# A change to a kernel

A Trainium2 kernel in raw Bass. Each change is traced through the code before it is run; then its result is given, and at the end why.

## The inputs

The reference program's inputs, by name, type and shape:

~~~text
x: float32 [3327, 512]
adj: int32 [3327, 3327]
L0_gnn_w_self: float32 [512, 512]
L0_gnn_w_neigh: float32 [512, 512]
L1_gnn_W: float32 [512, 512]
L1_gnn_a: float32 [256, 1]
L2_gnn_W_lin: float32 [512, 512]
L2_gnn_attn_w: float32 [128]
L3_gnn_W_self: float32 [512, 512]
L3_gnn_b_self: float32 [512]
L3_gnn_W_nb: float32 [512, 512]
L3_gnn_b_nb: float32 [512]
L3_gnn_W_comb: float32 [1024, 512]
L3_gnn_b_comb: float32 [512]
~~~

## The kernel

This version passes the check below. Parts that the changes do not touch are left out, as marked.

~~~python
import concourse.bass as bass
from concourse import mybir
from contextlib import ExitStack
P = 128
N, D = 3327, 512
T = (N + P - 1) // P
NP = T * P
TAIL = N - (T - 1) * P
SPLIT = 120
K = D // P
HALF = NP // 2
CT = 4
# ... lines 13 to 22 left out
U8 = mybir.dt.uint8
# ... lines 24 to 26 left out
AX = mybir.AxisListType
class Chain:
    def __init__(self, eng, sem, per_step=0, step=0):
        self.eng, self.sem, self.at, self.per, self.n = eng, sem, step * per_step, per_step, 0
# ... lines 31 to 38 left out
def in_pairs(n, body):
    for t in range(n):
        body(t, t % 2)
def in_fours(n, body):
    for s in range(n):
        body(s, s % 4)
def skewed(body):
    for j in range(-2, T + 1):
        body(j, j % 2)
def nodes(a, t, lo=0, hi=P):
    n0 = 2 * P * (t // 2) + t % 2
    return a[n0 + 2 * lo:min(n0 + 2 * hi - 1, N):2]
def exists(t):
    return 0 <= t < T
class Layer0Inputs:
    def __init__(self, nc, ctx, x, adj, w):
        def sb(name, shape, dt=F32):
            return ctx.enter_context(nc.sbuf_tensor("l0_" + name, shape, dt, side="right"))
        def sem(name):
            return ctx.enter_context(nc.semaphore("l0_" + name))
        self.x, self.adj, self.w = x, adj, w
        self.rows = [sb(f"rows{i}", [P, HALF], I32) for i in range(2)]
        self.x0row = sb("x0row", [P, NP])
# ... lines 62 to 67 stand in the diff
        self.folds_stored = sem("folds_stored")
        self.rows_in = [sem(f"rows_in{i}") for i in range(2)]
        self.x_in = [sem(f"x_in{i}") for i in range(2)]
    def load(self, sp):
        for hf in range(2):
            width = HALF if hf == 0 else N - HALF
            sp.dma_start(self.rows[hf][:, 0:width],
                         nodes(self.adj, 0)[:, hf * HALF:hf * HALF + width]).then_inc(self.rows_in[hf], 16)
        sp.dma_start(self.xin[0][:], nodes(self.x, 0)).then_inc(self.x_in[0], 16)
        sp.dma_start(self.w1[:], self.w["L1_gnn_W"].rearrange("(k p) c -> p k c", p=P)).then_inc(self.consts_in, 16)
        sp.dma_start(self.avec[:], self.w["L1_gnn_a"].rearrange("a b -> (a b)").partition_broadcast(P)
                     ).then_inc(self.consts_in, 16)
def weights_block(nc, w, scr, ident, ones, first, done_with):
    with ExitStack() as ctx:
        def sb(name, shape, dt=F32):
            return ctx.enter_context(nc.sbuf_tensor("w_" + name, shape, dt))
        def sem(name):
            done_with.append(nc.alloc_semaphore("w_" + name))
            return done_with[-1]
        folded = ["L3_gnn_W_self", "L3_gnn_W_nb"]
        turned = ["L0_gnn_w_self", "L2_gnn_W_lin"]
        names = folded + turned
        src = {n: sb(n, [P, K, D]) for n in names}
        trans = {n: first.w0 if n == "L0_gnn_w_self" else sb(n + "_t", [P, K, D]) for n in names}
        wneigh = sb("wneigh", [P, K, D])
        comb = sb("comb", [P, 2 * K, D])
        fold = [sb(f"fold{i}", [P, K, D]) for i in range(2)]
        bcol = sb("bcol", [P, 2, K])
        bwide = sb("bwide", [P, 2 * K, P])
        bcomb = sb("bcomb", [P, D])
# ... lines 98 to 103 stand in the diff
        loaded, consts, matrix_done, bank_read, chain = (
            sem("loaded"), sem("consts"), sem("matrix_done"), sem("bank_read"), sem("chain"))
# ... lines 106 to 112 stand in the diff
        block = ctx.enter_context(nc.Block())
        @block.sync
        def _(sp):
            def rows(ap):
                return ap.rearrange("(k p) c -> p k c", p=P)
            w_comb = rows(w["L3_gnn_W_comb"])
            for i, n in enumerate(folded):
                sp.dma_start(src[n][:], rows(w[n])).then_inc(mat_in[n], 16)
                sp.dma_start(comb[:, i * K:(i + 1) * K, :], w_comb[:, i * K:(i + 1) * K, :]).then_inc(comb_in[i], 16)
            for n in turned:
                sp.dma_start(src[n][:], rows(w[n])).then_inc(mat_in[n], 16)
            sp.dma_start(wneigh[:], rows(w["L0_gnn_w_neigh"])).then_inc(loaded, 16)
            sp.dma_start(bcomb[:], w["L3_gnn_b_comb"].partition_broadcast(P)).then_inc(loaded, 16)
            with nc.allow_non_contiguous_dma("two bias vectors laid over partitions"):
                sp.dma_start(bcol[:, 0, :], w["L3_gnn_b_self"].rearrange("(k p) -> p k", p=P)).then_inc(bcol_in, 16)
                sp.dma_start(bcol[:, 1, :], w["L3_gnn_b_nb"].rearrange("(k p) -> p k", p=P)).then_inc(bcol_in, 16)
            first.load(sp)
            for i in range(2):
                sp.wait_ge(bank_read, 2 * K * (i + 1))
                sp.dma_start(scr["fold"][i], fold[i][:]).then_inc(stored, 16)
            sp.wait_ge(bank_read, 6 * K)
            sp.dma_start(scr["w2t"], trans["L2_gnn_W_lin"][:]).then_inc(stored, 16)
            sp.wait_ge(bank_read, 6 * K + 1)
            sp.dma_start(scr["bias"], bias[:]).then_inc(stored, 16)
        @block.scalar
        def _(act):
            tail = (T - 1) * P
            x0_in = w["x"][0:tail, 0:1].rearrange("(t p) a -> p (t a)", p=P)
            with nc.allow_non_contiguous_dma("the first column of x, a row of it to a partition"):
# ... lines 142 to 145 left out
            for c in range(NCH):
                w0 = chunk_tiles(c) * P
                act.wait_ge(x0_done, c + 1)
                nc.scalar.copy(first.x0row[:, c * CW:c * CW + w0], px0[c % 2][:, 0:w0]).then_inc(first.x0_in, 1)
        @block.gpsimd
        def _(pool):
            pc = Chain(pool, pool_chain)
# ... lines 153 to 157 left out
            for i in range(2):
                last = nc.gpsimd.tensor_copy(bwide[:, i * K:(i + 1) * K, :],
                                             bcol[:, i, :].unsqueeze(2).to_broadcast([P, K, P]))
            last.then_inc(wide_ready, 1)
        @block.tensor
        def _(pe):
            pe.wait_ge(consts, 1)
            m = 0
            def turn(n, m):
                pe.wait_ge(mat_in[n], 16)
                for k in range(K):
                    if m >= 2:
                        pe.wait_ge(bank_read, m - 1)
                    for o in range(K):
                        last = nc.tensor.transpose(ps[m % 2][:, o * P:(o + 1) * P],
# ... lines 173 to 176 left out
            def fold_in(i, m):
                pe.wait_ge(bank_read, m)
                pe.wait_ge(comb_in[i], 16)
                for f in range(K):
                    if f >= 2:
                        pe.wait_ge(bank_read, m - 1)
                    for c in range(K):
                        last = nc.tensor.matmul(ps[m % 2][:], trans[folded[i]][:, c, f * P:(f + 1) * P],
# ... lines 185 to 188 left out
            def x0_rows():
                pe.wait_ge(x0col_in, 3 * 16)
                for c in range(NCH):
                    if c >= 2:
                        pe.wait_ge(first.x0_in, c - 1)
                    for i in range(chunk_tiles(c)):
                        t = c * CT + i
                        last = nc.tensor.matmul(px0[c % 2][:, i * P:(i + 1) * P], x0col[:, t:t + 1].to_broadcast([P, P]),
# ... lines 197 to 205 left out
            for c in range(2 * K):
                last = nc.tensor.matmul(ps[m % 2][:], bwide[:, c, :], comb[:, c, :],
# ... lines 208 to 210 left out
            pe.wait_ge(bank_read, m - 1)
            pe.wait_ge(diag_ready, 1)
            nc.tensor.matmul(ps[m % 2][:], ones[:], ndiag[:].rearrange("p k c -> p (k c)"),
                             start=True, stop=True).then_inc(matrix_done, 1)
        @block.vector
        def _(dve):
            link = Chain(dve, chain)
            nc.vector.memset(x0col[:, T - 1:T], 0.0).then_inc(x0col_zero, 1)
            outs = [trans[folded[0]], fold[0], trans[folded[1]], fold[1], trans[turned[0]], trans[turned[1]]]
            m = 0
            for dst in outs:
                for k in range(K):
                    dve.wait_ge(matrix_done, m + 1)
                    nc.vector.tensor_copy(dst[:, k, :], ps[m % 2][:]).then_inc(bank_read, 1)
                    m += 1
            dve.wait_ge(loaded, 16 * n_loads)
            link(nc.vector.reduce_sum(nsum[:], wneigh[:], AX.X))
            for k in range(K):
                last = nc.vector.tensor_scalar(ndiag[:, k, :], ident[:], nsum[:, k:k + 1], None, ALU.mult)
            last.then_inc(diag_ready, 1)
            dve.wait_ge(matrix_done, m + 1)
            nc.vector.tensor_tensor(bias[:], ps[m % 2][:], bcomb[:], ALU.add).then_inc(bank_read, 1)
# ... lines 233 to 238 stand in the diff
        def sb(name, shape, dt=F32):
            return ctx.enter_context(nc.sbuf_tensor("l0_" + name, shape, dt))
        def pb(name, shape, dt=F32):
# ... lines 242 to 251 stand in the diff
        xs, xsum = sb("xs", [P, K, T]), sb("xsum", [P, K])
        s2 = [sb(f"s2_{i}", [P, 2]) for i in range(2)]
        deg2 = [sb(f"deg2_{i}", [P, 2]) for i in range(2)]
        s1 = [sb(f"s1_{i}", [P, 1]) for i in range(2)]
        s = sb("s_i", [P, 1])
        st = sb("st", [P, 6])
        spacer = sb("spacer", [P, 1])
        mv = sb("mv", [P, 2])
        ve = sb("ve", [P, 1])
# ... lines 261 to 270 stand in the diff
            sem("s_ready"), sem("y_read"), sem("res_done"), sem("var_ready"), sem("std_ready"), sem("x1_ready"))
        s_guarded = sem("s_guarded")
        px1_done, x1T_ready, h_done, h_ready = sem("px1_done"), sem("x1T_ready"), sem("h_done"), sem("h_ready")
        rows_free = [sem(f"rows_free{i}") for i in range(2)]
        x1_stored = [sem(f"x1_stored{i}") for i in range(2)]
        xsum_ready, hmean_done, rstd_ready = sem("xsum_ready"), sem("hmean_done"), sem("rstd_ready")
        ones_set = sem("ones_set")
        x1_t = scr["x1"].rearrange("(t p) c -> t p c", p=P)
        cols16 = adjT[:].rearrange("p b i two -> p b (i two)").bitcast(U16)
        block = ctx.enter_context(nc.Block())
        @block.sync
        def _(sp):
            def body(t, b):
                if t == 0:
                    return
                for hf in range(2):
                    if hf == 1 and t >= 2:
                        features(t - 1, 1 - b)
                    width = HALF if hf == 0 else N - HALF
                    at = slice(hf * HALF, hf * HALF + width)
                    sp.wait_ge(rows_free[hf], 2 * t)
                    if t == T - 1:
                        sp.wait_ge(last_pad, hf + 1)
                        for lo, hi in ((0, SPLIT), (SPLIT, TAIL)):
                            sp.dma_start(rows[hf][lo:hi, 0:width],
                                         nodes(adj, t, lo, hi)[:, at]).then_inc(rows_in[hf], 16)
                    else:
                        sp.dma_start(rows[hf][:, 0:width], nodes(adj, t)[:, at]).then_inc(rows_in[hf], 16)
                columns(t - 1, 1 - b)
            def columns(t, b):
                sp.wait_ge(conv_done, 2 * t + 2)
                if t == 0:
                    sp.wait_ge(first.folds_stored, 4 * 16)
                sp.dma_start_transpose(cols16[:, :, t * P:(t + 1) * P], rows8[b][:].bitcast(U16)).then_inc(cols_in[b], 16)
            def features(t, b):
                if warm(t):
                    sp.wait_ge(res_done, t - 1)
                if t == T - 1:
                    sp.wait_ge(last_pad, 3)
                    for lo, hi in ((0, SPLIT), (SPLIT, TAIL)):
                        sp.dma_start(xin[b][lo:hi, :], nodes(x, t, lo, hi)).then_inc(x_in[b], 16)
                else:
                    sp.dma_start(xin[b][:], nodes(x, t)).then_inc(x_in[b], 16)
# ... lines 314 to 319 left out
        def _(pool):
            nc.gpsimd.memset(rows[1][:, HALF - 1:HALF], 0).then_inc(pads_zero, 1)
            pool.wait_ge(first.folds_stored, 4 * 16)
# ... lines 323 to 335 left out
            def body(j, b):
                if exists(j + 1):
                    degrees(j + 1, 1 - b)
                if exists(j - 1):
# ... lines 340 to 344 left out
        def _(pe):
            pe.wait_ge(consts_in, 32)
            def transpose0(t, b):
                pe.wait_ge(x_in[b], 8 * (t - b) + 16 + (16 if t == T - 1 else 0))
                if not (t == 0):
                    pe.wait_ge(xT_ready, t)
                for k in range(K):
                    last = nc.tensor.transpose(p_x[:, k * P:(k + 1) * P], xin[b][:, k * P:(k + 1) * P], ident[:])
                last.then_inc(px_done, 1)
            def project0(t):
                pe.wait_ge(xT_ready, t + 1)
                if not (t == 0):
                    pe.wait_ge(y_read, t)
                for k in range(K):
                    last = nc.tensor.matmul(p_y[:], xT[:, k, :], w0[:, k, :], start=(k == 0), stop=(k == K - 1))
                last.then_inc(y_done, 1)
            def transpose1(t, b):
                pe.wait_ge(x1_ready, t + 1)
                if not (t == 0):
                    pe.wait_ge(x1T_ready, t)
                for k in range(K):
                    last = nc.tensor.transpose(p_x1[:, k * P:(k + 1) * P], x1[b][:, k * P:(k + 1) * P], ident[:])
                last.then_inc(px1_done, 1)
            def project1(t):
                pe.wait_ge(x1T_ready, t + 1)
# ... lines 370 to 376 stand in the diff
                    project0(j)
                if exists(j - 1):
                    transpose1(j - 1, 1 - b)
                if exists(j + 1):
                    transpose0(j + 1, 1 - b)
                if exists(j - 1):
                    project1(j - 1)
            skewed(body)
            pe.wait_ge(xsum_ready, 1)
            for k in range(K):
                last = nc.tensor.matmul(p_y[:], xsum[:, k:k + 1].to_broadcast([P, P]), w1[:, k, :],
                                        start=(k == 0), stop=(k == K - 1))
            last.then_inc(hmean_done, 1)
        @block.scalar
        def _(act):
            def convert(t, b, hf):
                edge = 16 if t == T - 1 else 0
                act.wait_ge(rows_in[hf], 16 * t + 16 + edge)
                if warm(t):
                    act.wait_ge(cols_in[b], 8 * (t - b))
                elif t == 0 and hf == 0:
                    act.wait_ge(pads_zero, 1)
                if hf == 0 and warm(t):
                    act.wait_ge(s_ready, t - 1)
                nc.scalar.activation(rows8[b][:, hf * HALF:(hf + 1) * HALF], rows[hf][:], ACT.Copy,
                                     accum_out=deg2[b][:, hf:hf + 1]).then_inc(conv_done, 1)
            def release(t, hf):
                act.wait_ge(conv_done, 2 * t + hf + 1)
                act.sem_inc(rows_free[hf], 1)
            def turned0(t):
                act.wait_ge(px_done, t + 1)
                if not (t == 0):
                    act.wait_ge(y_done, t)
                nc.scalar.copy(xT[:].rearrange("p k c -> p (k c)"), p_x[:]).then_inc(xT_ready, 1)
            def turned1(t):
                act.wait_ge(px1_done, t + 1)
                if not (t == 0):
                    act.wait_ge(h_done, t)
                for k in range(K):
                    last = nc.scalar.activation(x1T[:, k, :], p_x1[:, k * P:(k + 1) * P], ACT.Copy,
                                                accum_out=xs[:, k, t:t + 1])
                last.then_inc(x1T_ready, 1)
            def root(t):
                act.wait_ge(var_ready, t + 1)
# ... lines 421 to 426 stand in the diff
                    convert(j + 2, b, 0)
                    release(j + 2, 0)
                if exists(j - 1):
                    turned1(j - 1)
                if exists(j + 2):
                    convert(j + 2, b, 1)
                    release(j + 2, 1)
                if exists(j + 1):
                    turned0(j + 1)
                if exists(j):
                    root(j)
                if exists(j - 1):
                    projected(j - 1)
            skewed(body)
            act.wait_ge(hmean_done, 1)
            nc.scalar.mul(hmean[:], p_y[:], 1.0 / N)
        @block.vector
        def _(dve):
            def sums(t, b, hf):
                edge = 16 if t == T - 1 else 0
                dve.wait_ge(rows_in[hf], 16 * t + 16 + edge)
                if hf == 0 and warm(t):
                    dve.wait_ge(s_ready, t - 1)
                if t == 0:
                    dve.wait_ge(pads_zero, 1)
                    dve.wait_ge(x0_in, NCH)
                if t > 0 or hf > 0:
                    dve.wait_ge(sum_done, 2 * t + hf)
                nc.vector.scalar_tensor_tensor(
                    out=prod[:, 0:HALF], in0=rows[hf][:], scalar=1.0, in1=x0row[:, hf * HALF:(hf + 1) * HALF],
                    op0=ALU.mult, op1=ALU.mult, accum_out=s2[b][:, hf:hf + 1]).then_inc(sum_done, 1)
                dve.wait_ge(sum_done, 2 * t + hf + 1)
                dve.sem_inc(rows_free[hf], 1)
# ... lines 460 to 477 stand in the diff
                    dve.wait_ge(x1_stored[b], 8 * (t - b))
                    dve.wait_ge(px1_done, t - 1)
                dve.wait_ge(s_ready, t + 1)
                nc.vector.scalar_tensor_tensor(out=s[:], in0=degree[:, bass.ds(t, 1)], scalar=1.0, in1=s1[b][:],
# ... lines 482 to 488 stand in the diff
                dve.wait_ge(y_read, t + 1)
                nc.vector.scalar_tensor_tensor(out=res[:], in0=res[:], scalar=0.0, in1=xin[b][:],
                                               op0=ALU.max, op1=ALU.add).then_inc(res_done, 1)
                dve.wait_ge(res_done, t + 1)
                link(nc.vector.bn_stats(st[:], res[:]))
                nc.vector.memset(spacer[:], 0.0)
                link(nc.vector.bn_aggr(mv[:], st[:]))
                nc.vector.tensor_scalar(ve[:], mv[:, 1:2], EPS, None, ALU.add).then_inc(var_ready, 1)
                link.done()
            def scale(t, b):
                res = x1[b]
                dve.wait_ge(std_ready, t + 1)
                nc.vector.reciprocal(rstd[:], sd[:]).then_inc(rstd_ready, 1)
                dve.wait_ge(rstd_ready, t + 1)
                nc.vector.tensor_scalar(x1[b][:], res[:], mv[:, 0:1], rstd[:], ALU.subtract,
                                        ALU.mult).then_inc(x1_ready, 1)
# ... lines 505 to 512 stand in the diff
                    sums(j + 2, b, 1)
                if exists(j):
                    scale(j, b)
                if j == T - 3:
                    nc.vector.memset(xin[1][96:P, :], 0.0).then_inc(last_pad, 1)
                if j == T - 1:
# ... lines 519 to 525 stand in the diff
        self.ident, self.h, self.scores, self.extra, self.mean = ident, h, scores, extra, mean
        self.rho_rows = rho_rows
        self.x_in_t = x_old.rearrange("(t p) c -> t p c", p=P)
        self.x_out_t = x_new.rearrange("(t p) c -> t p c", p=P)
        self.parts = [(i, min(P, H * T - i)) for i in range(0, H * T, P)]
        sb, sem = self.sb, self.sem
        self.Bj, self.qj, self.rho = sb("Bj", [P, T, H]), sb("qj", [P, T, H]), sb("rho", [P, H, T])
        self.smax, self.smax_all = sb("smax", [P, H]), sb("smax_all", [P, H])
        self.rden = sb("rden", [P, CT, H])
        self.xin = [sb(f"xin{i}", [P, D]) for i in range(2)]
        self.z, self.rl = sb("z", [P, D]), sb("rl", [P, D])
        self.e = sb("e", [P, D]) if mean is not None else None
        self.mone, self.mhalf, self.epsc = sb("mone", [P, 1]), sb("mhalf", [P, 1]), sb("epsc", [P, 1])
        self.sm, self.nm, self.ss, self.var, self.rstd, self.shift = (
            sb(n, [P, 1]) for n in ("sm", "nm", "ss", "var", "rstd", "shift"))
        (self.smax_ready, self.smax_all_ready, self.args_ready, self.exps_ready, self.rhoT_done,
         self.rhoT_out, self.rho_stored, self.hB_ready, self.chain, self.const_ready) = (
            sem(n) for n in ("smax_ready", "smax_all_ready", "args_ready", "exps_ready", "rhoT_done",
                             "rhoT_out", "rho_stored", "hB_ready", "chain", "const_ready"))
        self.hB0_ready = sem("hB0_ready")
        self.x_in = [sem(f"x_in{i}") for i in range(2)]
        self.x_out = [sem(f"x_out{i}") for i in range(2)]
        (self.den_ready, self.rden_ready, self.z_ready, self.elu_ready, self.sum_ready, self.r_ready,
# ... lines 549 to 551 left out
    def sb(self, name, shape, dt=F32):
        return self.ctx.enter_context(self.nc.sbuf_tensor(self.tag + name, shape, dt))
    def sem(self, name):
        return self.ctx.enter_context(self.nc.semaphore(self.tag + name))
    def vector_factors(self, dve):
        nc, H, scores = self.nc, self.H, self.scores
        link = Chain(dve, self.chain)
        sj, si = scores[:, :, H:2 * H], scores[:, :, 0:H]
# ... lines 560 to 562 left out
        nc.vector.reduce_max(self.smax[:], sj.rearrange("p t h -> p h t"), AX.X).then_inc(self.smax_ready, 1)
        dve.wait_ge(self.smax_all_ready, 1)
        top = self.smax_all[:].unsqueeze(1).to_broadcast([P, T, H])
        nc.vector.tensor_tensor(si, si, top, ALU.add)
        link(nc.vector.tensor_tensor(sj, sj, top, ALU.subtract))
        nc.vector.tensor_scalar(si, si, 1.0 - SLOPE, 60.0, ALU.mult, ALU.min)
# ... lines 569 to 587 left out
    def scalar_exps(self, act):
        nc, H, scores = self.nc, self.H, self.scores
        act.wait_ge(self.args_ready, 1)
        nc.scalar.activation(self.qj[:], scores[:, :, H:2 * H], ACT.Exp, scale=SLOPE - 1.0).then_inc(self.exps_ready, 1)
        nc.scalar.activation(self.rho[:].rearrange("p h t -> p t h"), scores[:, :, 0:H], ACT.Exp).then_inc(self.exps_ready, 1)
        nc.scalar.activation(self.Bj[:], scores[:, :, H:2 * H], ACT.Exp).then_inc(self.exps_ready, 1)
# ... lines 594 to 599 left out
    def vector_scale(self, dve):
        h = self.h
        self.nc.vector.tensor_tensor(h[:, :, 0, :], h[:, :, 0, :], self.Bj[:, :, 0:1].to_broadcast([P, T, self.d + 1]),
                                     ALU.mult).then_inc(self.hB0_ready, 1)
# ... lines 604 to 611 left out
    def pool_denominators(self, pool, att, c, at, width):
        nc, H, d = self.nc, self.H, self.d
        den = att[:, 0:width, :, d]
        nc.gpsimd.tensor_tensor(den, den, self.extra[:, bass.ds(at, width)].unsqueeze(2).to_broadcast([P, width, H]),
                                ALU.add).then_inc(self.den_ready, 1)
        pool.wait_ge(self.den_ready, c + 1)
        nc.gpsimd.tensor_tensor(self.rden[:, 0:width, :], den,
                                self.mone[:].unsqueeze(2).to_broadcast([P, width, H]),
                                ALU.pow).then_inc(self.rden_ready, 1)
        pool.wait_ge(self.rden_ready, c + 1)
    def pool_tile(self, pool, att, n, i):
        nc, H, d, z, e, rl = self.nc, self.H, self.d, self.z, self.e, self.rl
        b = n % 2
        x = self.xin[b]
        if not (n == 0):
            pool.wait_ge(self.tile_done, n)
        ins = nc.gpsimd.tensor_tensor(z[:].rearrange("p (h d) -> p h d", d=d), att[:, i, :, 0:d],
                                      self.rden[:, i, :].unsqueeze(2).to_broadcast([P, H, d]), ALU.mult)
        if self.mean is not None:
            nc.gpsimd.tensor_tensor(e[:], self.mean[:], self.extra[:, bass.ds(n, 1)].to_broadcast([P, D]),
                                    ALU.mult).then_inc(self.z_ready, 1)
# ... lines 633 to 646 left out
    def scalar_tile(self, act, n, i=0):
        nc, z, e, rl = self.nc, self.z, self.e, self.rl
        b = n % 2
        x = self.xin[b]
# ... lines 651 to 677 left out
class Projection2:
    STORED = AT1[-2]
    def __init__(self, nc, ctx, layer1, free_bank, attn_w, w2t, ident, h, scores):
        self.nc, self.layer1, self.ident, self.h, self.scores = nc, layer1, ident, h, scores
        self.H, self.d, self.attn_w, self.w2t, self.x_t = 8, 64, attn_w, w2t, layer1.x_out_t
        def sb(name, shape):
            return ctx.enter_context(nc.sbuf_tensor("p2_" + name, shape, F32))
        def pb(name):
            return ctx.enter_context(nc.psum_tensor("p2_" + name, [P, D], F32))
        def sem(name):
            return ctx.enter_context(nc.semaphore("p2_" + name))
        self.w2, self.avec, self.prod = sb("w2", [P, K, D]), sb("avec", [P, 2 * self.d]), sb("prod", [P, 2 * D])
        self.xin = [sb(f"xin{i}", [P, D]) for i in range(2)]
        self.xT = [sb(f"xT{i}", [P, K, P]) for i in range(2)]
        self.p_x, self.p_h = [free_bank, pb("px1")], [pb("ph0"), pb("ph1")]
        self.consts_in, self.px_done, self.xT_ready, self.h_done, self.h_ready, self.prod_ready, self.score_done = (
            sem(n) for n in ("consts_in", "px_done", "xT_ready", "h_done", "h_ready", "prod_ready", "score_done"))
        self.x_in = [sem(f"x_in{i}") for i in range(2)]
    def sync_consts(self, sp):
        sp.dma_start(self.w2[:], self.w2t).then_inc(self.consts_in, 16)
        sp.dma_start(self.avec[:], self.attn_w.partition_broadcast(P)).then_inc(self.consts_in, 16)
    def sync(self, sp):
        def load(t, b):
            if warm(t):
                sp.wait_ge(self.px_done, t - 1)
            sp.dma_start(self.xin[b][:], self.x_t[t]).then_inc(self.x_in[b], 16)
# ... lines 704 to 712 left out
    def tensor(self, pe):
        nc, p_x, p_h, xin, xT = self.nc, self.p_x, self.p_h, self.xin, self.xT
        pe.wait_ge(self.consts_in, 32)
        def transposes(t, b):
# ... lines 717 to 719 left out
            for k in range(K):
                last = nc.tensor.transpose(p_x[b][:, k * P:(k + 1) * P], xin[b][:, k * P:(k + 1) * P], self.ident[:])
            last.then_inc(self.px_done, 1)
        def project(t, b):
            pe.wait_ge(self.xT_ready, t + 1)
            if not (t < 2):
                pe.wait_ge(self.h_ready, t - 1)
            for k in range(K):
                last = nc.tensor.matmul(p_h[b][:], xT[b][:, k, :], self.w2[:, k, :], start=(k == 0), stop=(k == K - 1))
# ... lines 729 to 735 left out
    def vector(self, dve):
        nc, H, d, h, prod = self.nc, self.H, self.d, self.h, self.prod
        nc.vector.memset(h[:, :, :, d:d + 1], 1.0)
        def head_scores(t):
            dve.wait_ge(self.h_ready, t + 1)
            for k in range(2):
                nc.vector.tensor_tensor(prod[:, k * D:(k + 1) * D].rearrange("p (h d) -> p h d", d=d), h[:, t, :, 0:d],
                                        self.avec[:, k * d:(k + 1) * d].unsqueeze(1).to_broadcast([P, H, d]),
                                        ALU.mult).then_inc(self.prod_ready, 1)
            dve.wait_ge(self.prod_ready, 2 * t + 2)
            nc.vector.reduce_sum(self.scores[:, t, 0:2 * H], prod[:].rearrange("p (h d) -> p h d", d=d),
                                 AX.X).then_inc(self.score_done, 1)
            dve.wait_ge(self.score_done, t + 1)
        def copy_h(t, b):
            dve.wait_ge(self.h_done, t + 1)
            nc.vector.tensor_copy(h[:, t, :, 0:d],
                                  self.p_h[b][:].rearrange("p (h d) -> p h d", d=d)).then_inc(self.h_ready, 1)
        def body(t, b):
# ... lines 754 to 757 left out
            if warm(t):
                head_scores(t - 2)
            if not (t == 0):
                copy_h(t - 1, 1 - b)
        dve.wait_ge(self.consts_in, 32)
        in_pairs(T, body)
        copy_h(T - 1, 1)
        head_scores(T - 2)
        head_scores(T - 1)
def attention1_block(nc, scr, ident, adjT, h, h_next, scores, empty, hmean, attn_w):
    H, d = 4, 128
    W = 4
    banks = [(0, 3), (3, 1)]
    with ExitStack() as ctx:
        A = Attention(nc, ctx, "a1_", H, scr["x1"], scr["x2"], scr["rho"], ident, h, scores, empty, hmean)
# ... lines 773 to 780 left out
        P2 = Projection2(nc, ctx, A, p_rho, attn_w, scr["w2t"], ident, h_next, scores)
# ... lines 782 to 800 left out
        def _(dve):
# ... lines 802 to 805 left out
            for c in range(NCH):
                w, i0 = SIZE1[c] * P, AT1[c] * P
                for head in range(H):
                    dve.wait_ge(rho_in[head % 2], 32 * c + 16 * (head // 2) + 16)
                    for j in range(T):
                        n = T * (H * c + head) + j
                        dve.wait_ge(w_free, n + 1)
                        nc.vector.scalar_tensor_tensor(
                            out=wgt[n % W][:, 0:w], in0=rho_b[head % 2][:, 0:w], scalar=A.qj[:, j, head:head + 1],
                            in1=adjT[:, j // 2, i0:i0 + w, j % 2], op0=ALU.max, op1=ALU.mult).then_inc(w_ready, 1)
# ... lines 816 to 849 left out
        def _(act):
            A.scalar_exps(act)
            A.scalar_scale(act)
            for c in range(NCH):
                for head in range(H):
                    act.wait_ge(w_free, W + T * (H * c + head + 1))
                    for m, (i0, cnt) in enumerate(banks):
                        cnt = min(i0 + cnt, SIZE1[c]) - i0
                        if cnt > 0:
                            last = nc.scalar.copy(att[c % 2][:, i0:i0 + cnt, head, :],
# ... lines 860 to 866 left out
class Factors2:
    def __init__(self, nc, ctx, H, ident, scores, rho_rows, rows):
        self.nc, self.H, self.ident, self.scores, self.rho_rows = nc, H, ident, scores, rho_rows
        self.parts = [(i, min(P, H * T - i)) for i in range(0, H * T, P)]
        def sb(name, shape):
            return ctx.enter_context(nc.sbuf_tensor("f2_" + name, shape, F32))
        def sem(name):
            return ctx.enter_context(nc.semaphore("f2_" + name))
        self.Bj, self.qj, self.rho = sb("Bj", [P, T, H]), sb("qj", [P, T, H]), sb("rho", [P, H, T])
        self.smax, self.smax_all = sb("smax", [P, H]), sb("smax_all", [P, H])
        self.rows = rows
        (self.smax_ready, self.smax_all_ready, self.args_ready, self.exps_ready, self.rhoT_done, self.rhoT_out,
         self.rho_stored, self.chain) = (
            sem(n) for n in ("smax_ready", "smax_all_ready", "args_ready", "exps_ready", "rhoT_done", "rhoT_out",
                             "rho_stored", "chain"))
    def vector(self, dve, bank):
        nc, H, scores = self.nc, self.H, self.scores
        sj, si = scores[:, :, H:2 * H], scores[:, :, 0:H]
        nc.vector.reduce_max(self.smax[:], sj.rearrange("p t h -> p h t"), AX.X).then_inc(self.smax_ready, 1)
        dve.wait_ge(self.smax_all_ready, 1)
        top = self.smax_all[:].unsqueeze(1).to_broadcast([P, T, H])
        nc.vector.tensor_tensor(si, si, top, ALU.add).then_inc(self.chain, 1)
        nc.vector.tensor_tensor(sj, sj, top, ALU.subtract).then_inc(self.chain, 1)
        dve.wait_ge(self.chain, 2)
        nc.vector.tensor_scalar(si, si, 1.0 - SLOPE, 60.0, ALU.mult, ALU.min).then_inc(self.args_ready, 1)
        nc.vector.tensor_scalar(sj, sj, -75.0, None, ALU.max).then_inc(self.args_ready, 1)
        for i, (r0, n) in enumerate(self.parts):
            dve.wait_ge(self.rhoT_done, len(self.parts))
            nc.vector.tensor_copy(self.rows[0:n, i * P:(i + 1) * P],
# ... lines 896 to 904 left out
    def sync(self, sp):
        sp.wait_ge(self.rhoT_out, len(self.parts))
        for i, (r0, n) in enumerate(self.parts):
            sp.dma_start(self.rho_rows[r0:r0 + n, :], self.rows[0:n, i * P:(i + 1) * P]).then_inc(self.rho_stored, 16)
        sp.wait_ge(self.rho_stored, 16 * len(self.parts))
    def scalar(self, act):
        nc, H, scores = self.nc, self.H, self.scores
        act.wait_ge(self.args_ready, 2)
        nc.scalar.activation(self.rho[:].rearrange("p h t -> p t h"), scores[:, :, 0:H], ACT.Exp).then_inc(self.exps_ready, 1)
        nc.scalar.activation(self.Bj[:], scores[:, :, H:2 * H], ACT.Exp).then_inc(self.exps_ready, 1)
        nc.scalar.activation(self.qj[:], scores[:, :, H:2 * H], ACT.Exp, scale=SLOPE - 1.0).then_inc(self.exps_ready, 1)
# ... lines 916 to 919 left out
def attention2_block(nc, scr, ident, adjT, h, scores, padrow, w_nb, w_nb_in):
    H, d = 8, 64
# ... lines 922 to 927 left out
    with ExitStack() as ctx:
        def sb(name, shape, dt=F32):
            return ctx.enter_context(nc.sbuf_tensor("a2_" + name, shape, dt))
        def sem(name):
            return ctx.enter_context(nc.semaphore("a2_" + name))
        turned = sb("turned", [P, 3, HT, 32])
        F = Factors2(nc, ctx, H, ident, scores, scr["rho"], turned[:].rearrange("p k t c -> p (k t c)"))
# ... lines 935 to 951 left out
        xin = [rho_b[0][:, i * D:(i + 1) * D] for i in range(2)]
# ... lines 953 to 964 left out
        (consts_in, px_done, xT_ready, zmm_done, z_ready) = (
            sem(n) for n in ("consts_in", "px_done", "xT_ready", "zmm_done", "z_ready"))
# ... lines 967 to 977 left out
        def _(sp):
            F.sync(sp)
            by_head = scr["rho"].rearrange("(h t) p -> h (t p)", h=H)
            for u in range(U):
# ... lines 982 to 993 left out
                if u == U - 2:
                    for b in range(2):
                        sp.wait_ge(ln_out[b], 16 * ((HT + 1 - b) // 2))
                    sp.dma_start(w_self[:], scr["fold"][0]).then_inc(consts_in, 16)
                    sp.dma_start(bias, scr["bias"]).then_inc(consts_in, 16)
# ... lines 999 to 1003 left out
            for t in range(2):
                sp.dma_start(xin[t], x3_t[t]).then_inc(z_in[t], 16)
# ... lines 1006 to 1008 left out
            for t in range(2, T + 2):
                if t < HT:
                    sp.wait_ge(px_done, t - 1)
                    sp.dma_start(xin[t % 2], x3_t[t]).then_inc(z_in[t % 2], 16)
# ... lines 1013 to 1019 left out
        def _(dve):
# ... lines 1021 to 1023 left out
            nc.vector.tensor_tensor(h[:, :, 0, :], h[:, :, 0, :], F.Bj[:, :, 0:1].to_broadcast([P, T, d + 1]),
                                    ALU.mult).then_inc(hB0_ready, 1)
# ... lines 1026 to 1039 left out
            for u in range(U):
                half, head = u // H, u % H
                dve.wait_ge(rho_in[u % 2], 16 * (u // 2) + 16)
                for j in range(T):
# ... lines 1044 to 1046 left out
                    nc.vector.scalar_tensor_tensor(
                        out=wgt[:, n % W, :], in0=rho_b[u % 2][:], scalar=F.qj[:, j, head:head + 1],
                        in1=adjT[:, j // 2, half * FD:(half + 1) * FD, j % 2], op0=ALU.max, op1=ALU.mult).then_inc(w_ready, 1)
# ... lines 1050 to 1058 left out
            def add_bias(t):
                if t == 0:
                    dve.wait_ge(consts_in, 32)
# ... lines 1062 to 1065 left out
            for k in range(HT):
# ... lines 1067 to 1076 left out
                nc.vector.tensor_scalar(nm_b[:, k:k + 1], mv[:, k, 0:1], -1.0, None, ALU.mult).then_inc(tail_var, 1)
# ... lines 1078 to 1082 left out
        def _(pe):
            F.tensor(pe, bank)
            for u in range(U):
                head = u % H
                for j in range(T):
# ... lines 1088 to 1097 left out
                    weights = [h[:, j, head, 0:32], h[:, j, head, 32:64], h[:, j, head, d:d + 1].to_broadcast([P, 32])]
# ... lines 1099 to 1105 left out
            def transposes(t):
# ... lines 1107 to 1112 left out
                row = xin[t % 2] if t < HT else xr[:, t - HT, :]
# ... lines 1114 to 1116 left out
            def project_z(t):
                if t == 0:
                    pe.wait_ge(consts_in, 32)
# ... lines 1120 to 1150 left out
        def _(act):
# ... lines 1152 to 1191 left out
            def turned_x(t):
# ... lines 1193 to 1196 left out
                nc.scalar.copy(xT[t % 2].rearrange("p k c -> p (k c)"), p_x[t % 2][:]).then_inc(xT_ready, 1)
# ... lines 1198 to 1217 left out
def layer3_block(nc, out, scr, ident, adjT, degree, c2, w_nb, w_nb_in):
    with ExitStack() as ctx:
        def sem(name):
            return ctx.enter_context(nc.semaphore("l3_" + name))
# ... lines 1222 to 1227 left out
        with c2:
# ... lines 1229 to 1250 left out
            def _(act):
                def high(t, b):
                    act.wait_ge(ymm_done, t + 1)
                    nc.scalar.copy(parts[:, t, 0, :], p_y[b][:]).then_inc(hi_ready, 1)
# ... lines 1255 to 1262 left out
        def sb(name, shape, dt=F32):
            return ctx.enter_context(nc.sbuf_tensor("l3_" + name, shape, dt))
        C = 4
        cols = [sb(f"cols{i}", [P, CW], F32R) for i in range(C)]
        xin = [sb(f"xres{i}", [P, D]) for i in range(2)]
# ... lines 1268 to 1274 left out
        cols_ready, cols_free, sum_done, chain, acc_read, var_ready, rstd_ready, o_ready, chain0, res_ready = (
            sem("cols_ready"), sem("cols_free"), sem("sum_done"), sem("chain"), sem("acc_read"),
# ... lines 1277 to 1282 left out
        def _(sp):
            def load(t, b):
                if warm(t):
                    sp.wait_ge(o_out[b], 8 * (t - b))
                sp.dma_start(xin[b][:], x_t[t]).then_inc(in_[b], 16)
# ... lines 1288 to 1305 left out
        def _(act):
            act.sem_inc(cols_free, C)
            def group(g, gb):
                w = chunk_tiles(g) * P
                def convert(j, b):
                    b = (b + T * gb) % C
                    act.wait_ge(cols_free, T * g + j + 1)
                    nc.scalar.copy(cols[b][:, 0:w],
# ... lines 1314 to 1318 left out
        def _(pe):
            def group(g, gb):
                def step(j, b):
                    b = (b + T * gb) % C
                    first, end = j == 0, j == T - 1
                    if first and warm(g):
                        pe.wait_ge(acc_read, CT * (g - 1))
                    pe.wait_ge(cols_ready, T * g + j + 1)
                    for i in range(chunk_tiles(g)):
                        for k in range(2):
                            last = nc.tensor.matmul(acc[gb][i][:], cols[b][:, i * P:(i + 1) * P],
                                                    parts[:, bass.ds(j, 1), k, :].rearrange("p a c -> p (a c)"),
                                                    start=first and k == 0, stop=end and k == 1)
# ... lines 1332 to 1345 left out
        def _(dve):
# ... lines 1347 to 1353 left out
            def tile(t, b, sums):
                link = Chain(dve, chain, 2, t)
                dve.wait_ge(in_[b], 16 * (t - b) + 32)
                nc.vector.scalar_tensor_tensor(out=zin[b][:], in0=sums[:], scalar=rdeg[:, bass.ds(t, 1)], in1=zin[b][:],
                                               op0=ALU.mult, op1=ALU.add).then_inc(acc_read, 1)
                dve.wait_ge(acc_read, t + 1)
                nc.vector.scalar_tensor_tensor(out=xin[b][:], in0=zin[b][:], scalar=0.0, in1=xin[b][:],
                                               op0=ALU.max, op1=ALU.add).then_inc(res_ready, 1)
                dve.wait_ge(res_ready, t + 1)
                link(nc.vector.bn_stats(st[:], xin[b][:]))
# ... lines 1364 to 1367 left out
                nc.vector.tensor_scalar(zin[b][:], xin[b][:], mv[:, 0:1], rstd[:], ALU.subtract,
                                        ALU.mult).then_inc(o_ready, 1)
# ... lines 1370 to 1372 left out
def build(nc, w, out):
# ... lines 1374 to 1376 left out
    scr = {"w2t": dram("w2t", [P, K, D]), "fold": dram("fold", [2, P, K, D]),
           "bias": dram("bias_all", [P, D]),
           "x1": dram("x1", [NP, D]), "x2": dram("x2", [NP, D]),
           "x3": dram("x3", [NP, D]), "att": dram("att", [NP, D]), "z": dram("z", [NP, D]), "x3T": dram("x3T", [T, P, K, P]),
           "rho": dram("rho", [8 * T, P])}
    with ExitStack() as ctx:
        def sb(name, shape, dt=F32):
            return ctx.enter_context(nc.sbuf_tensor(name, shape, dt))
# ... lines 1385 to 1387 left out
        first = Layer0Inputs(nc, inputs0, x, adj, w)
        done_with = []
        zeroed = nc.alloc_semaphore("pad_zeroed")
        weights_block(nc, w, scr, ident, ones, first, done_with)
# ... lines 1392 to 1394 left out
        adjT = sb("adjT", [P, T // 2, NP, 2], U8)
        with ExitStack() as c2:
            hbuf = c2.enter_context(nc.sbuf_tensor("hbuf", [P, T * (D + 8)], F32))
            scores = c2.enter_context(nc.sbuf_tensor("scores", [P, T, 16], F32))
# ... lines 1399 to 1401 left out
            hmean = c4.enter_context(nc.sbuf_tensor("hmean", [P, D], F32))
            layer0_block(nc, x, adj, first, scr, ident, adjT, h1, scores, degree, hmean, ones)
# ... lines 1404 to 1406 left out
            attention1_block(nc, scr, ident, adjT, h1, h2, scores, empty, hmean, w["L2_gnn_attn_w"])
# ... lines 1408 to 1411 left out
            attention2_block(nc, scr, ident, adjT, h2, scores, padrow, w_nb, w_nb_in)
# ... lines 1413 to 1439 left out
~~~

## The check

Each version is built for the chip and then run in the instruction-level simulator with its race detector on. The run must end, and the outputs must be finite and agree with the reference within bounds. A version can fail by a data race, a semaphore race, a deadlock, NaN or inf, wrong values, a read of memory that it has not written, or a refusal by the build. The simulator fills memory that was never written with NaN and refuses most reads of bytes that still belong to an earlier tile.

## Change 1, to the kernel above

~~~diff
--- before.py
+++ after.py
@@ -62,6 +62,7 @@
         self.w0 = sb("w0", [P, K, D])
         self.w1 = sb("w1", [P, K, D])
         self.avec = sb("avec", [P, D // 2])
+        self.w1a = sb("w1a", [P, K, 8])
         self.nrow = sb("nrow", [P, D])
         self.xin = [sb(f"xin{i}", [P, D]) for i in range(2)]
         self.consts_in, self.x0_in = sem("consts_in"), sem("x0_in")
@@ -98,6 +99,7 @@
         bias = sb("bias", [P, D])
         nsum = sb("nsum", [P, K])
         ndiag = sb("ndiag", [P, K, P])
+        prod = sb("prod", [P, 2, 2, 4, P])
         x0col = sb("x0col", [P, T])
         ps = [ctx.enter_context(nc.psum_tensor(f"w_ps{i}", [P, D], F32)) for i in range(2)]
         px0 = [ctx.enter_context(nc.psum_tensor(f"w_px0_{i}", [P, CW], F32)) for i in range(2)]
@@ -106,7 +108,7 @@
         x0col_zero, x0col_in, x0_done = sem("x0col_zero"), sem("x0col_in"), sem("x0_done")
         stored, bcol_in = first.folds_stored, sem("bcol_in")
         wide_ready, diag_ready = sem("wide_ready"), sem("diag_ready")
-        pool_chain = sem("pool_chain")
+        pool_chain, prod_ready = sem("pool_chain"), sem("prod_ready")
         mat_in = {n: sem(f"{n}_in") for n in names}
         comb_in = [sem(f"comb_in{i}") for i in range(2)]
         n_loads = 2
@@ -233,6 +235,16 @@
             m += 1
             dve.wait_ge(matrix_done, m + 1)
             nc.vector.tensor_copy(first.nrow[:], ps[m % 2][:]).then_inc(bank_read, 1)
+            dve.wait_ge(first.consts_in, 32)
+            for k in range(K):
+                for i in range(2):
+                    nc.vector.tensor_tensor(prod[:, k % 2, i, :, :], first.w1[:, k, :].rearrange("p (h d) -> p h d", d=P),
+                                            first.avec[:, i * P:(i + 1) * P].unsqueeze(1).to_broadcast([P, 4, P]),
+                                            ALU.mult).then_inc(prod_ready, 1)
+                dve.wait_ge(prod_ready, 3 * k + 2)
+                nc.vector.reduce_sum(first.w1a[:, k, :].rearrange("p (i h) -> p i h", h=4), prod[:, k % 2, :, :, :],
+                                     AX.X).then_inc(prod_ready, 1)
+                dve.wait_ge(prod_ready, 3 * k + 3)
 def layer0_block(nc, x, adj, first, scr, ident, adjT, h, scores, degree, hmean, ones):
     H, d = 4, 128
     with ExitStack() as ctx:
@@ -242,10 +254,10 @@
             return ctx.enter_context(nc.psum_tensor("l0_" + name, shape, dt))
         def sem(name):
             return ctx.enter_context(nc.semaphore("l0_" + name))
-        rows, x0row, w0, w1, avec, nrow, xin = (
-            first.rows, first.x0row, first.w0, first.w1, first.avec, first.nrow, first.xin)
+        rows, x0row, w0, w1, nrow, xin = (
+            first.rows, first.x0row, first.w0, first.w1, first.nrow, first.xin)
         consts_in, x0_in, rows_in, x_in = first.consts_in, first.x0_in, first.rows_in, first.x_in
-        rows8 = [sb(f"rows8_{i}", [P, NP], U8) for i in range(2)]
+        rows8 = [sb(f"rows8_{i}", [P, NP], U8) for i in range(1)] * 2
         xT = sb("xT", [P, K, P])
         x1 = [sb(f"x1{i}", [P, D]) for i in range(2)]
         x1T = sb("x1T", [P, K, P])
@@ -261,10 +273,11 @@
         sd = sb("sd", [P, 1])
         rstd = sb("rstd", [P, 1])
         p_x, p_y, p_x1, p_h = pb("px", [P, D]), pb("py", [P, D]), pb("px1", [P, D]), pb("ph", [P, D])
-        prod = pb("prod", [P, 4 * D])
+        prod = sb("prod", [P, HALF], BF16)
+        p_s = pb("ps", [P, 2 * H])[:]
         sum_done, score_done = sem("sum_done"), sem("score_done")
         pads_zero, last_pad = sem("pads_zero"), sem("last_pad")
-        chain, prods_ready = sem("chain"), sem("prods_ready")
+        chain = sem("chain")
         conv_done, cols_in = sem("conv_done"), [sem(f"cols_in{i}") for i in range(2)]
         px_done, xT_ready, y_done = sem("px_done"), sem("xT_ready"), sem("y_done")
         s_ready, y_read, res_done, var_ready, std_ready, x1_ready = (
@@ -370,7 +383,11 @@
                 if not (t == 0):
                     pe.wait_ge(h_ready, t)
                 for k in range(K):
-                    last = nc.tensor.matmul(p_h[:], x1T[:, k, :], w1[:, k, :], start=(k == 0), stop=(k == K - 1))
+                    nc.tensor.matmul(p_h[:], x1T[:, k, :], w1[:, k, :], start=(k == 0), stop=(k == K - 1))
+                if t > 0:
+                    pe.wait_ge(score_done, t)
+                for k in range(K):
+                    last = nc.tensor.matmul(p_s, x1T[:, k, :], first.w1a[:, k, :], start=(k == 0), stop=(k == K - 1))
                 last.then_inc(h_done, 1)
             def body(j, b):
                 if exists(j):
@@ -421,6 +438,7 @@
                 nc.scalar.activation(sd[:], ve[:], ACT.Sqrt).then_inc(std_ready, 1)
             def projected(t):
                 act.wait_ge(h_done, t + 1)
+                nc.scalar.copy(scores[:, t, 0:2 * H], p_s).then_inc(score_done, 1)
                 nc.scalar.copy(h[:, t, :, 0:d], p_h[:].rearrange("p (h d) -> p h d", d=d)).then_inc(h_ready, 1)
             def body(j, b):
                 if exists(j + 2):
@@ -460,18 +478,7 @@
                 if t == T - 2:
                     dve.wait_ge(conv_done, 2 * t + hf + 1)
                     nc.vector.memset(rows[hf][96:P, :], 0).then_inc(last_pad, 1)
-            def head_scores(t):
-                dve.wait_ge(h_ready, t + 1)
-                for k in range(2):
-                    nc.vector.tensor_tensor(prod[:, k * D:(k + 1) * D].rearrange("p (h d) -> p h d", d=d), h[:, t, :, 0:d],
-                                            avec[:, k * d:(k + 1) * d].unsqueeze(1).to_broadcast([P, H, d]),
-                                            ALU.mult).then_inc(prods_ready, 1)
-                dve.wait_ge(prods_ready, 2 * t + 2)
-                nc.vector.reduce_sum(scores[:, t, 0:2 * H], prod[:, 0:2 * D].rearrange("p (h d) -> p h d", d=d),
-                                     AX.X).then_inc(score_done, 1)
-                dve.wait_ge(score_done, t + 1)
             def norm(t, b):
-                first = t == 0
                 link = Chain(dve, chain, 2, t)
                 res = x1[b]
                 if warm(t):
@@ -482,7 +489,7 @@
                                                op0=ALU.min, op1=ALU.mult).then_inc(s_guarded, 1)
                 dve.wait_ge(s_guarded, t + 1)
                 dve.wait_ge(y_done, t + 1)
-                if first:
+                if t == 0:
                     dve.wait_ge(consts_in, 32)
                 nc.vector.scalar_tensor_tensor(out=res[:], in0=nrow[:], scalar=s[:], in1=p_y[:],
                                                op0=ALU.mult, op1=ALU.add).then_inc(y_read, 1)
@@ -505,8 +512,6 @@
             def body(j, b):
                 if exists(j + 2):
                     sums(j + 2, b, 0)
-                if exists(j - 2):
-                    head_scores(j - 2)
                 if exists(j):
                     norm(j, b)
                 if exists(j + 2):
@@ -519,7 +524,6 @@
                     dve.wait_ge(x1T_ready, T)
                     nc.vector.reduce_sum(xsum[:], xs[:], AX.X).then_inc(xsum_ready, 1)
             skewed(body)
-            head_scores(T - 1)
 class Attention:
     def __init__(self, nc, ctx, tag, H, x_old, x_new, rho_rows, ident, h, scores, extra, mean):
         self.nc, self.ctx, self.tag, self.H, self.d = nc, ctx, tag, H, D // H
~~~

### Trace

1. The diff in order.
 - Layer0Inputs gains `w1a` [P, 4, 8] fp32, 128 bytes per partition.
 - weights_block gains `prod` [P, 2, 2, 4, P], 8192 bytes, and the semaphore `prod_ready`.
 - The Vector stream of weights_block gains a loop that fills `first.w1a`.
 - layer0_block drops the name `avec`, and `rows8` becomes one buffer listed twice: `for i in range(1)] * 2`.
 - `prod` moves from four PSUM banks to SBUF as [P, HALF] BF16. PSUM gains `p_s` [P, 8]. `prods_ready` goes.
 - project1 adds four matmuls into `p_s` behind a `score_done` wait.
 - `projected` adds a copy from `p_s` to `scores`.
 - `head_scores` and its calls go, and `first` in norm becomes `t == 0`.

2. Constants: T = 26, NP = 3328, HALF = 1664, K = 4. SBUF in layer 0: `rows8` gives back 3328 bytes, `prod` takes 1664 x 2 = 3328, and `w1a` takes 128, so the net is +128. The visible large tensors are adjT 86528, hbuf 54080, scores 1664, hmean 2048, the inputs 50304 (rows 13312, x0row 13312, w0 and w1 16384, avec 1024, nrow 2048, xin 4096, w1a 128) and layer 0 about 15500. That makes about 210,100, plus ident and ones where those are 512 each, against about 208 KiB = 212,992 by the Trainium skill's SBUF page. The exact total rests on left-out allocations, but nothing printed puts it over. weights_block holds roughly 165 KiB including its inputs, without adjT, so 8 KiB more fits. PSUM falls from eight banks to five.

3. The w1a loop. At k = 0, two products raise `prod_ready` to 2, the wait is 3*0+2 = 2, the reduce makes it 3, and the next wait is 3. At k = 1: 5, then 6. At k = 3: 11, then 12. The slot `k % 2` is reused only after the reduce that read it was waited for. `dve.wait_ge(first.consts_in, 32)` covers both loads, w1 and avec, since 32 is the whole sum of two increments. `first.load(sp)` is issued before SP's `bank_read` waits, so Vector waits on nothing that needs this loop. No cycle.

4. Does w1a hold the right numbers? Column i*4+h is the sum over d of W[:, h, d] * a[i, d]. The old scores were h·a with k outer and head inner, the same order. Then x1 @ w1a gives the same eight scores. The matmul operands are [128, 128] and [128, 8] with an 8-column fp32 output in PSUM, which is legal.

5. `p_s` traffic. At t = 0 there is no wait. The last `p_s` matmul carries `h_done`, and the Trainium skill's TensorE page says matmuls complete in program order, so `h_done` also covers `p_h`. ACT waits `h_done >= t + 1`, copies `p_s`, and raises `score_done` to t + 1. At t = 1 the PE waits `score_done >= 1`, and at t = 25 it waits 25. `x1T` is rewritten by turned1 only after `h_done >= t`, which now falls after the `p_s` matmuls. Closed.

6. Removed head_scores took its waits on `h_ready`, `prods_ready` and `score_done` along. It was the Vector reader of `h` and the writer of `scores`. Neither role remains on Vector inside layer 0, and the shared `prod` is now written only by `sums`, each behind `dve.wait_ge(sum_done, 2 * t + hf)`. The output `prod` is BF16, but it is a throwaway; the sum goes to `s2` in fp32.

7. `rows8` as one buffer. Question: what keeps convert of tile t from writing while the transposing DMA of tile t - 1 still reads? The writer is `nc.scalar.activation(rows8[b][:, hf * HALF:(hf + 1) * HALF], ...)`. Its waits are `rows_in[hf]`, then `if warm(t): act.wait_ge(cols_in[b], 8 * (t - b))`, and for hf = 0 and warm t, `s_ready >= t - 1`. The reader is `sp.dma_start_transpose(cols16[...], rows8[b][:].bitcast(U16)).then_inc(cols_in[b], 16)`.

8. First trips by hand. convert(0, 0, 0) and convert(0, 0, 1) raise `conv_done` to 2. SP's body(1, 1) issues the row loads of tile 1 for both halves and only then calls columns(0, 0), which waits `conv_done >= 2` and `folds_stored >= 64` and reads all of `rows8`. ACT's convert(1, 1, 0) needs `rows_in[0] >= 32`, raised by a load issued before columns(0). Tile 1 is not warm: the waits used with warm, such as `8 * (t - b)`, would ask 0 there. So nothing makes convert(1) follow columns(0).

9. A middle trip, t = 2, b = 0. convert(2, 0, 0) waits `cols_in[0] >= 16`, the completion of columns(0). The transpose of tile 1 counts on `cols_in[1]`, which this convert does not wait for. SP issues the loads of tile 2 before columns(1, 1), so `rows_in` gives no order either. `s_ready >= 1` concerns Pool's work for tile 0. At t = 25, b = 1, the wait is `cols_in[1] >= 192`, the twelve odd transposes up to t = 23, and t = 24 on `cols_in[0]` stays unordered.

10. Can another chain supply the order? `release` waits for `conv_done` and raises `rows_free`, which guards `rows`, not `rows8`. The waits in ACT's loop between the two converts concern `px1_done` and `px_done`. In the old layout the two-buffer parity was exactly what these `cols_in[b]` counts matched; now both parities name the same 3328 bytes. The DMA reading and the ScalarE writing are separate agents, so only a semaphore could order them.

11. Weighing. The write of tile t against the DMA read of tile t - 1 is unordered on every schedule, first at t = 1. Corrupt adjacency bytes would follow in value terms, but the race detector meets the conflicting accesses first. Space, the `w1a` loop and the `p_s` handshake show no fault in the printed lines. The forecast is a data race on `rows8`.

Verdict before the run: it fails with a data race (chance of passing: 3 in 100).

### Result

The version failed with a data race.

~~~text
RaceCondition: Single-core race (core 0)
WRITE(l0_rows8_0) without proper synchronization with prior op READ(l0_rows8_0) that updates l0_cols_in0 to 16, but this WRITE only waited on l0_cols_in0 >= 0. The prior op is SDMA packets on HWDGE queue of SP (qSPDynamicHW) engines 0,1,2,3,4,5,6,7,8,9,10,11,12,13,14,15 (#21 on engine 0).
Prior Instruction I-385 :  SP DmaTransposeAnt wait:S[l0_folds_stored]>=64 out=[dt.uint16@adjT_set:[[43264, 128], [3328, 13], [1, 128]]] in=[dt.uint16@l0_rows8_0_set:[[1664, 128], [1, 1664]]] tile_src_rows=16 tile_src_cols=128  update:S[l0_cols_in0]+=16
Current Instruction I-1571 : ACT Activation wait:S[l0_rows_in0]>=32 out=[dt.uint8@l0_rows8_0_set:[[3328, 128], [1, 1664]], dt.float32@l0_deg2_1_set:[[2, 128], [1, 1]]] in=[dt.int32@l0_rows0_set:[[1664, 128], [1, 1664]], 0, 1, 0] func=ActivationFunctionType.Copy  update:S[l0_conv_done]++1
~~~

## Trying a fix

Steps 8 and 9 found it: convert(1) of ACT, I-1571, overwrites `l0_rows8_0` while I-385, columns(0), reads it. A repair needs every convert after tile 0 to await the previous tile's transpose, `cols_in[1 - b]` at 8 * (t + b), keeping one buffer.

~~~diff
--- before.py
+++ after.py
@@ -410,6 +410,6 @@
                 edge = 16 if t == T - 1 else 0
                 act.wait_ge(rows_in[hf], 16 * t + 16 + edge)
-                if warm(t):
-                    act.wait_ge(cols_in[b], 8 * (t - b))
+                if t > 0:
+                    act.wait_ge(cols_in[1 - b], 8 * (t + b))
                 elif t == 0 and hf == 0:
                     act.wait_ge(pads_zero, 1)
~~~

Tile 1 asks 16 of `cols_in[0]`, tile 2 asks 16 of `cols_in[1]`, tile 25 asks 208 of `cols_in[0]`: the full sums through the previous tile. The next increment there follows `conv_done` of tile t + 1. The risk is a cycle, but columns(t - 1) needs conversions already made, and the row loads and features before it need only work of earlier trips. Space is unchanged. A fault hidden in left-out lines or in the `p_s` path remains possible. Chance of passing: 87 in 100.

The patched version passed the check.

The run confirms the cause and shows no other fault that the check sees; the patched version was not run on a chip. The patch cures the fault, and with one buffer its order is no more than needed. All of the change stays. What it gives up is the overlap of tile t's conversion with the transpose of tile t - 1. The printed code shows no second place to mend.

## Why change 1 failed

The rule comes from the message and the code: an engine's write that is to follow a DMA read of the same bytes must be ordered after that DMA's completion. Before the change two buffers protected these lines: consecutive tiles used different ones, and the wait on `cols_in[b]` covered the transpose of tile t - 2. A chip would be exposed too, since the Trainium skill's architecture page calls unsynchronised concurrent access a real hazard; corruption there is not run.

The trace in hindsight. The cause was reached. Step 8 decided it, and the message names that pair.

Step 10 is false in "between the two converts concern `px1_done` and `px_done`": between the two converts of one trip stand `release`, waiting `conv_done`, and `turned1`, waiting `px1_done` and, after tile 0, `h_done`; `px_done` is awaited after the second, in `turned0`. If the converts of consecutive tiles are meant, the list is short as well: `turned0` also waits for `y_done` after tile 0, `root` for `var_ready` and `projected` for `h_done`. Step 7 leaves out the wait for `pads_zero` in the first convert of tile 0. Step 6 overstates with "each behind": the first `sums` call skips that wait under `if t > 0 or hf > 0`, and needs none. The finding is unaffected.

Recounted and holding: 50304, 86528, 54080, the banks eight to five, `prod_ready` 12, and 192 at t = 25. Step 2's total, Pool's part in `s_ready` and the definition of `warm` rest on left-out lines. The patched version keeps the `w1a` loop, the `p_s` handshake and the BF16 `prod`, so the check accepts all three.

To carry over. When a double buffer collapses to one, check from t = 1 on that the write of tile t is ordered after every read of tile t - 1, directly or through a chain. A guard kept from the two buffers may skip tile 1 and later cover only tile t - 2, as here.
